# Output stores moved from the sync queue to the scalar queue in a GNN layer kernel

A Trainium2 kernel in raw Bass, reviewed for correctness before it was run.

## The reference

~~~python
import numpy as np
import jax
import jax.numpy as jnp
def _softmax(x, axis=-1):
    return jax.nn.softmax(x, axis=axis)
def _gelu(x):
    return jax.nn.gelu(x, approximate=True)
def _silu(x):
    return jax.nn.silu(x)
def _sigmoid(x):
    return jax.nn.sigmoid(x)
def _layernorm(x, axis=-1, eps=1e-05):
    m = jnp.mean(x, axis=axis, keepdims=True)
    v = jnp.var(x, axis=axis, keepdims=True)
    return (x - m) / jnp.sqrt(v + eps)
def _scatter_add(tgt, idx, src, axis=0):
    return tgt.at[idx].add(src)
def _segment_sum(src, seg, n):
    return jax.ops.segment_sum(src, seg, n)
kernel_name = 'mk_gnn_preln_d1_gnn_r8_25a263'
def setup_inputs(seed: int=0):
    np.random.seed(seed)
    _w = jnp.asarray
    def _rec_inputs():
        import jax
        import jax.numpy as jnp
        _gk = jax.random.key(seed)
        x = -0.0001006 + 1 * jax.random.normal(jax.random.fold_in(_gk, 1), (6250, 96), jnp.float32)
        _s = jax.random.randint(jax.random.fold_in(_gk, 2), (100000,), 0, 6250, jnp.int32)
        _d = jax.random.randint(jax.random.fold_in(_gk, 3), (100000,), 0, 6250, jnp.int32)
        _loop = jnp.arange(6250, dtype=jnp.int32)
        src = jnp.concatenate([_s, _d, _loop])
        dst = jnp.concatenate([_d, _s, _loop])
        _o = jnp.argsort(dst, stable=True)
        src = src[_o]
        dst = dst[_o]
        edge_attr_96 = -4.21973e-05 + 0.999841 * jax.random.normal(jax.random.fold_in(_gk, 12), (206250, 96), jnp.float32)
        return (x, src, dst, edge_attr_96)
    x, src, dst, edge_attr_96 = _rec_inputs()
    def _L0_gnn_setup():
        import jax, jax.numpy as jnp
        import numpy as np
        N_NODES = 6250
        N_EDGES = 100000
        EMB = 96
        HID = 2 * EMB
        key = jax.random.key(seed)
        ks = jax.random.split(key, 8)
        h = jax.random.normal(ks[0], (N_NODES, EMB), dtype=jnp.float32)
        edge_attr = jax.random.normal(ks[1], (N_EDGES, EMB), dtype=jnp.float32)
        src = jax.random.randint(ks[2], (N_EDGES,), 0, N_NODES, dtype=jnp.int32)
        dst = jax.random.randint(ks[3], (N_EDGES,), 0, N_NODES, dtype=jnp.int32)
        W1 = jax.random.normal(ks[4], (EMB, HID), dtype=jnp.float32) * (1.0 / np.sqrt(EMB))
        b1 = jnp.zeros((HID,), dtype=jnp.float32)
        W2 = jax.random.normal(ks[5], (HID, EMB), dtype=jnp.float32) * (1.0 / np.sqrt(HID))
        b2 = jnp.zeros((EMB,), dtype=jnp.float32)
        eps = jnp.zeros((1,), dtype=jnp.float32)
        return {'h': h, 'edge_attr': edge_attr, 'src': src, 'dst': dst, 'W1': W1, 'b1': b1, 'W2': W2, 'b2': b2, 'eps': eps}
    _L0_gnn_all = _L0_gnn_setup()
    _L0_gnn_in = {k: v for k, v in _L0_gnn_all.items() if k in ('W1', 'b1', 'W2', 'b2', 'eps')}
    del _L0_gnn_all
    return {'x': x, 'src': src, 'dst': dst, 'edge_attr_96': edge_attr_96, 'L0_gnn_W1': _L0_gnn_in['W1'], 'L0_gnn_b1': _L0_gnn_in['b1'], 'L0_gnn_W2': _L0_gnn_in['W2'], 'L0_gnn_b2': _L0_gnn_in['b2'], 'L0_gnn_eps': _L0_gnn_in['eps']}
def reference(x, src, dst, edge_attr_96, L0_gnn_W1, L0_gnn_b1, L0_gnn_W2, L0_gnn_b2, L0_gnn_eps):
    import jax
    import jax.numpy as jnp
    def _L0_gnn_ref(h, edge_attr, src, dst, W1, b1, W2, b2, eps):
        import jax, jax.numpy as jnp
        import numpy as np
        N_NODES = 6250
        N_EDGES = 100000
        EMB = 96
        HID = 2 * EMB
        m = h[src] + edge_attr
        aggr = jax.ops.segment_sum(m, dst, num_segments=N_NODES)
        hidden = jax.nn.relu(aggr @ W1 + b1)
        mlp_out = hidden @ W2 + b2
        out = (1.0 + eps[0]) * h + mlp_out
        return out
    h = jnp.maximum(_layernorm(x, axis=-1), 0.0)
    x = x + _L0_gnn_ref(h, edge_attr_96, src, dst, L0_gnn_W1, L0_gnn_b1, L0_gnn_W2, L0_gnn_b2, L0_gnn_eps)
    return x
_drawn_inputs = setup_inputs
def setup_inputs(seed=0):
    import zlib
    import numpy as np
    out = dict(_drawn_inputs(seed))
    spreads = {'L0_gnn_b1': (0.0, 0.8), 'L0_gnn_b2': (0.0, 0.8)}
    factors = {}
    for name, (base, spread) in spreads.items():
        noise = np.random.default_rng([zlib.crc32(name.encode()), seed]).standard_normal(out[name].shape)
        drawn = base * np.exp(spread * noise) if base else spread * noise
        out[name] = jnp.asarray(drawn.astype(out[name].dtype))
    for name, factor in factors.items():
        out[name] = (out[name] * factor).astype(out[name].dtype)
    return out
~~~

## The kernel before

This version passed the check below.

Parts that the change does not touch are left out, as marked.

~~~python
from contextlib import ExitStack
import concourse.bass as bass
from concourse import mybir
F32 = mybir.dt.float32
I32 = mybir.dt.int32
F16 = mybir.dt.float16
ALU = mybir.AluOpType
ACT = mybir.ActivationFunctionType
AX_X = mybir.AxisListType.X
P = 128
STEP = 32
TILE_NODES = 2
TPB = P // TILE_NODES
CHUNK = 16
CHUNKS = TPB // CHUNK
OCT = 8
OCTS = TPB // OCT
GROUP = 32
GROUPS = P // GROUP
GT = 10
TURN = 3
OBS = 4
WINS = 3
WINDOW = P // STEP
SPREAD = 64
SCALE = 4096.0
EDGES_AFTER = 2
RELU_AFTER = 4
SLOTS_AFTER = (10, 2, 0, 6, 10, 8, 4, 9)
SLOTS_FIRST = 0
GATHERED = 5
ATTACHED = (12, 20, 26, 32, 40)
TAIL_CUTS = (8, 18, 34)
FETCH_ROWS = 12
SOURCES_AT = (12, 20, 26)
STORE_LAG = 7
KEYS_AFTER = 24
DEVIATION_AT = (15, 24)
SCALAR_H = 46
RES_FIRST = 40
RES_ROWS = 8
def build(nc, x, src, dst, edge, w1, b1, w2, b2, eps, out):
    N, C = x.shape
    E = src.shape[0]
    H = w1.shape[1] // C
    NT = -(-N // P)
    NM = NT - GATHERED
    NLAST = N - (NT - 1) * P
    ZW = NT * TILE_NODES
    UNDER_H = NT - GROUPS * GT
    SAMPLES = -(-E // STEP)
    PAIRS = -(-NT // 2)
    MPAIRS = -(-NM // 2)
    GE = P * GT
    ELAST = E - GE
    GCOLS = PAIRS * 2 * GROUPS
    assert 0 < UNDER_H < GROUPS * GT and RES_FIRST == GROUPS * GT
    SLOT_CUTS = [sum(SLOTS_AFTER[:o]) for o in range(OCTS + 1)]
    assert SLOT_CUTS[OCTS] == NT
    assert ZW % 2 == 0 and NT <= SPREAD and len(ATTACHED) == GATHERED and not any(a % 2 for a in ATTACHED) and ATTACHED[-1] <= NM - 3
    DP = 126
    DW = 1632
    DK = DW // STEP
    DREST = E - DP * DW
    assert 0 < DREST < DW and DW % STEP == 0 and P * DK >= SAMPLES + WINDOW
    LASTROW = SAMPLES
    MAXR = -(-SAMPLES // 4) + 1
    HALF = 24
    FAR = 32767
    OUT_AT = P
    GATHERED_OUT_AT = 2 * P
    TURN_AT = 2 * P
    with ExitStack() as ctx:
        def sb(name, shape, dt=F32):
            return ctx.enter_context(nc.sbuf_tensor(name, shape, dt))
        def pb(name, shape, dt=F32):
            return ctx.enter_context(nc.psum_tensor(name, shape, dt))
        def sem(name):
            return ctx.enter_context(nc.semaphore(name))
        keys_dram = nc.dram_tensor("packed_keys", [P * DK, STEP * 2], I32).ap()
        h_dram = nc.dram_tensor("h_rows", [NT * P, 2 * C], F16).ap()
# ... lines 82 to 119 left out
        D = scratch[0][:, 0:DW + 1]
        S = scratch[1][:, 0:DW]
# ... lines 122 to 126 left out
        CONSTS_AT = 6 * NT + 2 * GCOLS
# ... lines 128 to 134 left out
        SH = PAIRS + 1
# ... lines 136 to 180 left out
        hid = sb("hid", [C + 1, H, P])
        ob = [sb(f"ob{k}", [P, C]) for k in range(OBS)]
        gather_agg = sb("gather_agg", [P, C])
        gather_aggT = sb("gather_aggT", [C, P])
        gather_hid = sb("gather_hid", [C + 1, H, P])
        gather_ob = sb("gather_ob", [P, C])
        zeros = sb("zeros", [P, P], F16)
        spare = sb("spare", [P, 1])
# ... lines 189 to 218 left out
        spread_done = sem("spread_done")
        tab_ready = sem("tab_ready")
        need_ready = sem("need_ready")
        spread_read = sem("spread_read")
# ... lines 223 to 253 left out
        out_done = sem("out_done")
        out_ready = sem("out_ready")
        out_stored = [sem(f"out_stored{k}") for k in range(OBS)]
        first_rel = sem("first_rel")
        first_hot = sem("first_hot")
# ... lines 259 to 268 left out
        gather_out_done = sem("gather_out_done")
        gather_out_ready = sem("gather_out_ready")
        gather_stored = sem("gather_stored")
        g_start = sem("g_start")
        g_row = sem("g_row_chain")
# ... lines 274 to 290 left out
        g_hid = sem("g_hid_ready")
        g_out_done = sem("g_out_done")
        g_out_ready = sem("g_out_ready")
        g_stored = sem("g_out_stored")
        ROWS = [slice(0, HALF), slice(HALF, NT)]
        THIRDS = [slice(0, 16), slice(16, 32), slice(32, NT)]
        RES = [(RES_FIRST, NT)] + [(t, t + RES_ROWS) for t in range(0, RES_FIRST, RES_ROWS)]
        def all_stored(engine):
            for k in range(OBS):
                engine.wait_ge(out_stored[k], 16 * len(range(k, NM, OBS)))
            engine.wait_ge(gather_stored, 16 * GATHERED)
        def edges_after(b):
            return EDGES_AFTER if b else 1
        def attached(b):
            return ATTACHED.index(b) if b in ATTACHED else None
        RUNS = []
        for b in range(NM):
            RUNS.append(b)
            if b in ATTACHED:
                RUNS.append(NM + ATTACHED.index(b))
        def run_of(b):
            return RUNS.index(b)
        def runs_until(b):
            return RUNS.index(b) + 1
        def gathered_buffer(j):
            return (j + 1) % 2
        def edge_rows(b):
            return edges[run_of(b) % TURN]
        block = ctx.enter_context(nc.Block())
        @block.sync
        def _(sp):
            sp.wait_ge(d_clear, 1)
            sp.dma_start(D[0:DP, :], bass.AP(dst.tensor, 0, [[DW, DP], [1, DW + 1]])).then_inc(d_in, 16)
            sp.dma_start(D[DP:DP + 1, 0:DREST], dst[DP * DW:E].rearrange("(o k) -> o k", o=1)).then_inc(d_in, 16)
            sp.wait_ge(s_clear, 1)
            sp.dma_start(S[0:DP, :], src[0:DP * DW].rearrange("(p k) -> p k", k=DW)).then_inc(s_in, 16)
            sp.dma_start(S[DP:DP + 1, 0:DREST], src[DP * DW:E].rearrange("(o k) -> o k", o=1)).then_inc(s_in, 16)
            sp.dma_start(x_sb[:, 0:HALF, :], x[0:HALF * P, :].rearrange("(t p) c -> p t c", p=P)).then_inc(x_in[0], 16)
            sp.dma_start(x_sb[:, HALF:NT - 1, :], x[HALF * P:(NT - 1) * P, :].rearrange("(t p) c -> p t c", p=P)).then_inc(x_in[1], 16)
            sp.wait_ge(x_clear, 1)
            sp.dma_start(x_sb[0:NLAST, NT - 1, :], x[(NT - 1) * P:N, :]).then_inc(x_in[1], 16)
            sp.wait_ge(words_ready, 1)
            sp.wait_ge(lows_ready, 1)
            sp.dma_start(keys_dram.rearrange("(p k) e -> p (k e)", p=P), packed.rearrange("p e two -> p (e two)")).then_inc(keys_stored, 16)
            with nc.allow_non_contiguous_dma(reason="bias of 192 values to columns"):
                sp.dma_start(b1_sb[:, :], b1.rearrange("(j c) -> c j", c=C)).then_inc(w_in, 16)
            sp.dma_start(w1_sb[:, :, :], w1.rearrange("k (j c) -> k j c", c=C)).then_inc(w_in, 16)
            sp.dma_start(w2_sb[0:C, :, :], w2.rearrange("(j k) c -> k j c", k=C)).then_inc(w_in, 16)
            sp.dma_start(w2_sb[C:C + 1, 0, :], b2.rearrange("(o c) -> o c", o=1)).then_inc(w_in, 16)
            sp.dma_start(eps_sb[:, :], eps.partition_broadcast(P)).then_inc(w_in, 16)
            def load(s):
                starts = []
                for g in range(GROUPS):
                    at = RUNS[s] * GROUPS + g
                    starts.append(sp.value_load(e_tab[0:1, at:at + 1], min_val=0, max_val=ELAST))
                    sp.dma_start(dst_sb[s % TURN][:, g, :], dst[bass.ds(starts[g], GE)].rearrange("(p t) -> p t", t=GT)).then_inc(ids_in[s % TURN], 16)
                for g in range(GROUPS):
                    sp.dma_start(edges[s % TURN][:, g, :, :], edge[bass.ds(starts[g], GE), :].rearrange("(p t) c -> p t c", t=GT)).then_inc(edges_in[s % TURN], 16)
            def load_sources(j):
                for g in range(GROUPS):
                    at = (NM + j) * GROUPS + g
                    e0 = sp.value_load(e_tab[0:1, at:at + 1], min_val=0, max_val=ELAST)
                    sp.dma_start(gather_src[:, j, g, :], src[bass.ds(e0, GE)].rearrange("(p t) -> p t", t=GT)).then_inc(gather_src_in[j], 16)
            def store_h(k):
                t0, t1 = ROWS[k].start, ROWS[k].stop
                sp.wait_ge(hl_ready, k + 1)
                sp.dma_start(h_dram[t0 * P:t1 * P, :].rearrange("(t p) c -> p t c", p=P), hl[:, t0:t1, :]).then_inc(h_stored, 16)
            def store(b):
                rows = min(P, N - b * P)
                sp.wait_ge(out_ready, b + 1)
                sp.dma_start(out[b * P:b * P + rows, :], ob[b % OBS][0:rows, :]).then_inc(out_stored[b % OBS], 16)
            def store_gathered(j):
                b = NM + j
                rows = min(P, N - b * P)
                sp.wait_ge(gather_out_ready, j + 1)
                sp.dma_start(out[b * P:b * P + rows, :], gather_ob[0:rows, :]).then_inc(gather_stored, 16)
            sp.wait_ge(tab_ready, 1)
            load(0)
            load(1)
            load(2)
            store_h(0)
            for s in range(TURN, NT):
                sp.wait_ge(edges_done, s - TURN + 1)
                load(s)
                if s == TURN:
                    load_sources(0)
                    store_h(1)
                if s == TURN + 1:
                    load_sources(1)
                if RUNS[s] >= NM:
                    continue
                b = RUNS[s]
                if b in SOURCES_AT:
                    load_sources(SOURCES_AT.index(b) + 2)
                if b >= STORE_LAG:
                    store(b - STORE_LAG)
                if attached(b - STORE_LAG) is not None:
                    store_gathered(attached(b - STORE_LAG))
            for b in range(NM - STORE_LAG, NM + 1):
                if attached(b) is not None and b >= NM - 1:
                    store_gathered(attached(b))
                if b == NM:
                    continue
                store(b)
                if attached(b) is not None and b < NM - 1:
                    store_gathered(attached(b))
            sp.wait_ge(need_ready, 1)
            passes = sp.value_load(need_i[0:1, 3:4], min_val=1, max_val=MAXR)
            all_stored(sp)
            at = sp.alloc_register("edge_row")
            total_passes = sp.alloc_register("sync_passes")
            sp.reg_mov(total_passes, 0)
            value = sp.alloc_register("sync_wait_value")
            def reached(signal, count):
                sp.reg_mov(value, count)
                sp.wait_ge(need_ready, 1)
                sp.wait_ge(signal, value)
            def general_block(b, rows):
                with sp.Fori(0, passes) as r:
                    n = sp.snap(total_passes, min_val=0, max_val=NT * MAXR)
                    reached(g_edges_done, n)
                    for g in range(GROUPS):
                        e0 = sp.value_load(e_gen[0:1, bass.ds(b * GROUPS + g, 1)], min_val=0, max_val=ELAST)
                        sp.reg_mov(at, e0 + r * GE)
                        sp.reg_alu(at, at, ELAST, ALU.min)
                        e1 = sp.snap(at, min_val=0, max_val=ELAST)
                        sp.dma_start(dst_sb[0][:, g, :], dst[bass.ds(e1, GE)].rearrange("(p t) -> p t", t=GT)).then_inc(g_ids_in, 16)
                        sp.dma_start(edges[0][:, g, :, :], edge[bass.ds(e1, GE), :].rearrange("(p t) c -> p t c", t=GT)).then_inc(g_edges_in, 16)
                    sp.reg_add(total_passes, total_passes, 1)
                reached(g_out_ready, b + 1)
                sp.dma_start(out[bass.ds(b * P, rows), :], ob[0][0:rows, :]).then_inc(g_stored, 16)
                reached(g_stored, (b + 1) * 16)
            with sp.If(passes > 1):
                with sp.Fori(0, NT - 1) as b:
                    general_block(b, P)
                general_block(NT - 1, NLAST)
        @block.gpsimd
        def _(pool):
            nc.gpsimd.iota(iota_i[:, :], [[1, P]], base=0, channel_multiplier=0).then_inc(iotas, 1)
            nc.gpsimd.iota(diff_i[:, :], [[1, P]], base=0, channel_multiplier=-1).then_inc(iotas, 1)
            nc.gpsimd.iota(z_marks_i[:, :], [[1, NT], [SPREAD, TILE_NODES]], base=0, channel_multiplier=0).then_inc(iotas, 1)
            nc.gpsimd.iota(base_i[:, :], [[SPREAD * TILE_NODES * P, PAIRS]], base=0, channel_multiplier=SPREAD * TILE_NODES).then_inc(iotas, 1)
            nc.gpsimd.iota(gbase_i[:, :], [[GROUP, GCOLS]], base=0, channel_multiplier=0).then_inc(iotas, 1)
            nc.gpsimd.iota(place_i[:, :], [[1, GT]], base=0, channel_multiplier=GT).then_inc(iotas, 1)
            nc.gpsimd.memset(ones[:, :], 1.0).then_inc(iotas, 1)
            pool.wait_ge(iotas, 7)
            nc.gpsimd.tensor_copy(gbase[:, :], gbase_i[:, :])
            nc.gpsimd.tensor_copy(place[:, :], place_i[:, :])
            nc.gpsimd.tensor_copy(base[:, :], base_i[:, :]).then_inc(bases_ready, 1)
            pool.wait_ge(bases_ready, 1)
            def window(index, to, done):
                nc.gpsimd.indirect_dma_start(out=to[:, :, :].rearrange("p e two -> p (e two)"), out_offset=None, in_=keys_dram,
                                             in_offset=bass.IndirectOffsetOnAxis(ap=index, axis=0)).then_inc(done, 16)
            def fetch(q):
                if q >= WINS:
                    pool.wait_ge(turned, q - WINS + 1)
                window(row_i[:, q:q + 1], win[q % WINS], win_in[q % WINS])
            pool.wait_ge(hist_done, 1)
            pool.wait_ge(words_ready, 1)
            nc.gpsimd.tensor_tensor(steps, D[0:DP + 1, 1:DW + 1], D[0:DP + 1, 0:DW], ALU.subtract).then_inc(steps_ready, 1)
            pool.wait_ge(row_ready, 1)
            pool.wait_ge(keys_stored, 16)
            for q in range(WINS):
                fetch(q)
            pool.wait_ge(w_in, 16 * 5)
            nc.gpsimd.tensor_scalar(eps_sb[:, :], eps_sb[:, :], 1.0, None, ALU.add).then_inc(eps_ready, 1)
            fetch(WINS)
            fetch(WINS + 1)
            pool.wait_ge(h_stored, 32)
            def gather_row(r):
                j, at = r // (GROUPS * GT), r % (GROUPS * GT)
                if j == 0:
                    if at == GROUPS * GT - UNDER_H:
# ... lines 464 to 477 left out
            for r in range(GATHERED * GROUPS * GT):
                if r and r % FETCH_ROWS == 0 and fetched < MPAIRS:
                    fetch(fetched)
                    fetched += 1
# ... lines 482 to 494 left out
            ROW_OPS = 2
            def general_block(b):
# ... lines 497 to 499 left out
                with pool.Fori(0, passes) as r:
                    n = pool.snap(total_passes, min_val=0, max_val=NT * MAXR)
                    nc.gpsimd.memset(spare[:, :], 0.0).then_inc(g_row, 1)
                    reached(g_row, n * (ROW_OPS + 1) + 1)
                    nc.gpsimd.tensor_scalar(xrow[:, :], xrow[:, :], 4.0, float(LASTROW), ALU.add, ALU.min).then_inc(g_row, 1)
                    reached(g_row, n * (ROW_OPS + 1) + 2)
                    nc.gpsimd.tensor_copy(xrow_i[:, :], xrow[:, :]).then_inc(g_row, 1)
# ... lines 507 to 517 left out
        def _(v):
# ... lines 519 to 612 left out
            chain(nc.vector.tensor_scalar(e_raw[:, :], oct_ps[:, 0, 0:GCOLS], float(STEP), None, ALU.mult))
            nc.vector.tensor_scalar(e_tab[:, :], e_raw[:, :], float(ELAST), None, ALU.min).then_inc(tab_ready, 1)
            nc.vector.tensor_copy(reach_row[:, :], key_ps[0:1, 2 * P:3 * P]).then_inc(spread_read, 1)
            chain(moments(26, 32))
# ... lines 617 to 628 left out
            def passes_needed():
                v.wait_ge(spread_read, 2)
                nc.vector.tensor_scalar(row[:, :], row[:, :], keep[:, 0:1], None, ALU.mult)
                chain(nc.vector.tensor_scalar(e_raw[:, :], e_raw[:, :], keep[:, 0:1], None, ALU.mult))
                nc.vector.tensor_scalar(e_gen[:, :], e_raw[:, :], float(ELAST), None, ALU.min)
                chain(nc.vector.tensor_tensor(span[:, 0:GCOLS - 1], ends[:, 1:GCOLS], span[:, 0:GCOLS - 1], ALU.subtract))
                nc.vector.tensor_reduce(need[:, 1:2], span[:, 0:GCOLS - 1], AX_X, ALU.max)
# ... lines 636 to 644 left out
                chain(nc.vector.tensor_tensor(need[:, 0:1], need[:, 0:1], need[:, 1:2], ALU.max))
                nc.vector.tensor_scalar(need_i[:, 3:4], need[:, 0:1], float(MAXR), None, ALU.min).then_inc(need_ready, 1)
            def residual(piece):
                rows = slice(*RES[piece])
                if piece == 0:
                    v.wait_ge(eps_ready, 1)
                    v.wait_ge(hl_ready, 2)
                nc.vector.scalar_tensor_tensor(x_sb[:, rows, :], h_sb[:, rows, :], eps_sb[:, 0:1], x_sb[:, rows, :],
                                               ALU.mult, ALU.add).then_inc(res_ready, 1)
            def keep_sorted():
# ... lines 655 to 687 left out
            def finish(b):
                v.wait_ge(out_done, b + 1)
                if b < RES_FIRST:
                    v.wait_ge(res_ready, 2 + b // RES_ROWS)
                if b >= OBS:
                    v.wait_ge(out_stored[b % OBS], 16 * (b // OBS))
                nc.vector.tensor_tensor(ob[b % OBS][:, :], x_sb[:, b, :], mlp_ps[:, OUT_AT:OUT_AT + C], ALU.add).then_inc(out_ready, 1)
            def gathered_hots(j):
                s = run_of(NM + j)
# ... lines 697 to 717 left out
            def finish_gathered(j):
                v.wait_ge(gather_out_done, j + 1)
                if j >= 1:
                    v.wait_ge(gather_stored, 16 * j)
                nc.vector.tensor_tensor(gather_ob[:, :], x_sb[:, NM + j, :], mlp_ps[:, GATHERED_OUT_AT:GATHERED_OUT_AT + C], ALU.add).then_inc(gather_out_ready, 1)
            for b in range(NM):
                if b == 1:
# ... lines 725 to 728 left out
                chunk(b, 0)
                if attached(b - 1) is not None:
                    join_gathered(attached(b - 1))
                if b == 0:
                    normal(2)
                    rest_of_h()
                    first_hots()
                if b == 2:
                    keep_sorted()
                if b % 2 == 0 and b // 2 + 1 < MPAIRS:
                    pick(b // 2 + 1)
                chunk(b, 1)
                if 1 <= b < NM - 1 and attached(b) is None:
                    edge_hots(b + 1)
                if attached(b) is not None:
                    gathered_hots(attached(b))
                if b >= 4:
                    finish(b - 4)
                if attached(b - 3) is not None:
                    finish_gathered(attached(b - 3))
                if b >= 2:
                    next_join(b - 2)
                if b == 1:
                    low_part(1)
                for c in range(2, CHUNKS):
                    chunk(b, c)
                    if (b == 0 or attached(b) is not None) and c == CHUNKS - 1:
                        edge_hots(b + 1)
                if 2 <= b < 2 + len(RES):
                    residual(b - 2)
            passes_needed()
            finish(NM - 4)
            if attached(NM - 3) is not None:
                finish_gathered(attached(NM - 3))
            next_join(NM - 2)
            finish(NM - 3)
# ... lines 765 to 776 left out
            REL_OPS = 4
            def general_block(b):
# ... lines 779 to 806 left out
                reached(g_out_done, b + 1)
                nc.vector.tensor_tensor(ob[0][:, :], x_sb[:, bass.ds(b, 1), :].rearrange("p o c -> p (o c)"),
                                        mlp_ps[:, OUT_AT:OUT_AT + C], ALU.add).then_inc(g_out_ready, 1)
            with v.If(passes > 1):
# ... lines 811 to 814 left out
        def _(act):
            def copy_keys(out, first, tiles):
                return nc.scalar.activation(
                    out[:, :, 0:tiles, :],
                    key_ps[:, 0:2 * P].rearrange("p (a t o) -> p a t o", a=2, o=1)[:, :, first:first + tiles, :].broadcast_to([P, 2, tiles, 2]),
                    ACT.Copy)
            def next_keys(q):
                act.wait_ge(turned, q + 1)
                if q >= 2:
                    act.wait_ge(z_ready, (2 * q - 2) * CHUNKS)
                copy_keys(key2[q % 2], 0, 2 * TPB).then_inc(key_read, 1)
            def read_octet(k, o):
                return nc.scalar.activation(
                    adj[k][:, :, 2 * OCT * o:2 * OCT * (o + 1)].rearrange("p h (t q) -> p t h q", q=2),
                    oct_ps[:, o % 2, :].rearrange("p (t w) -> p t w", w=P)[:, :, 0:ZW].rearrange("p t (h q) -> p t h q", q=2),
                    ACT.Copy, scale=1.0 / SCALE)
            def take_turned(to, at, scale):
                return nc.scalar.activation(to[:, :], key_ps[0:C, at:at + P], ACT.Copy, scale=scale)
            def relu(to, at):
                for j in range(H):
                    last = nc.scalar.activation(to[0:C, j, :], key_ps[0:C, at + P * j:at + P * (j + 1)], ACT.Relu, bias=b1_sb[:, j:j + 1])
                return last
            act.wait_ge(split_ready, 1)
            nc.scalar.activation(packed_lo, S_lo.rearrange("p (e o) -> p e o", o=1).broadcast_to([P, DW, 2]), ACT.Copy).then_inc(lows_ready, 1)
            def deviation(k):
                act.wait_ge(var_ready, k + 1)
                nc.scalar.activation(rstd[:, THIRDS[k]], stat[:, 2, THIRDS[k]], ACT.Sqrt).then_inc(std_ready, 1)
            def high_part(k):
                act.wait_ge(h_ready, k + 1)
                if k == 1:
                    act.wait_ge(h_rest, 1)
                nc.scalar.activation(hl[:, ROWS[k], 0:C], h_sb[:, ROWS[k], :], ACT.Copy, scale=SCALE).then_inc(high_ready, 1)
            deviation(0)
            act.wait_ge(falls_clear, 1)
            act.wait_ge(steps_ready, 1)
            nc.scalar.activation(steps.bitcast(F32), steps, ACT.Relu, scale=-1.0, accum_out=falls[:, 0:1]).then_inc(falls_ready, 1)
            for t in range(SCALAR_H):
                if t in DEVIATION_AT:
                    deviation(DEVIATION_AT.index(t) + 1)
                for k in range(3):
                    if t == THIRDS[k].start:
                        act.wait_ge(norm_ready, k + 1)
                last = nc.scalar.activation(h_sb[:, t, :], x_sb[:, t, :], ACT.Relu, bias=shift[:, t:t + 1], scale=rstd[:, t:t + 1])
                if t + 1 == HALF:
                    last.then_inc(h_ready, 1)
                if t + 1 == KEYS_AFTER:
                    next_keys(0)
                if t + 1 == HALF:
                    high_part(0)
            last.then_inc(h_ready, 1)
            high_part(1)
            act.wait_ge(w_in, 16 * 5)
            def next_turned(n):
                act.wait_ge(aggT_done, n + 1)
                take_turned(aggT, TURN_AT, 1.0).then_inc(aggT_ready, 1)
            def next_relu(n):
                act.wait_ge(hid_done, n + 1)
                if n >= 1:
                    act.wait_ge(out_done, n)
                relu(hid, TURN_AT).then_inc(hid_ready, 1)
            def next_hots(b):
                act.wait_ge(narrow_ready, b)
                if b >= 2:
                    act.wait_ge(edges_done, runs_until(b - 2))
                nc.scalar.activation(hot[b % 2][:, :, :], hot16[:, :, :], ACT.Copy).then_inc(hot_ready, 1)
            def gathered_hots(j):
                act.wait_ge(gather_narrow, j + 1)
                if j >= 1:
                    act.wait_ge(edges_done, runs_until(NM + j - 1))
                nc.scalar.activation(gather_hot[:, :, :], gather_hot16[:, :, :], ACT.Copy, scale=SCALE).then_inc(gather_wide, 1)
            for b in range(NM):
                here, behind = attached(b), attached(b - 1)
                for o in range(OCTS):
                    act.wait_ge(oct_done, b * OCTS + (o + 1))
                    read_octet(b % 2, o).then_inc(oct_read, 1)
                    if o == edges_after(b):
                        if b >= 2:
                            act.wait_ge(aggT_done, b - 1)
                        if b % 2 == 0 and b // 2 + 1 < MPAIRS:
                            next_keys(b // 2 + 1)
                        if behind is not None:
                            act.wait_ge(gather_aggT_done, behind + 1)
                            take_turned(gather_aggT, 0, 1.0 / SCALE).then_inc(gather_aggT_ready, 1)
                        if b >= 2:
                            next_turned(b - 2)
                        if here is not None:
                            gathered_hots(here)
                        if 1 <= b < NM - 1:
                            next_hots(b + 1)
                    if o == RELU_AFTER:
                        if b >= 2:
                            next_relu(b - 2)
                        if behind is not None:
                            act.wait_ge(gather_hid_done, behind + 1)
                            relu(gather_hid, 0).then_inc(gather_hid_ready, 1)
                if b == 0:
                    next_hots(1)
            for n in range(NM - 2, NM):
                next_turned(n)
                next_relu(n)
            act.wait_ge(need_ready, 1)
            passes = act.value_load(need_i[0:1, 3:4], min_val=1, max_val=MAXR)
            total_passes = act.alloc_register("scalar_passes")
            act.reg_mov(total_passes, 0)
            def general_block(b, half):
                with act.Fori(0, passes):
                    n = act.snap(total_passes, min_val=0, max_val=NT * MAXR)
                    act.wait_ge(g_turned, n + 1)
                    act.wait_ge(g_z, n * CHUNKS)
                    copy_keys(key2[0], TPB * half, TPB).then_inc(g_key_read, 1)
                    act.wait_ge(g_slots_done, n)
                    for o in range(OCTS):
                        act.wait_ge(g_oct_done, n * OCTS + (o + 1))
                        read_octet(0, o).then_inc(g_oct_read, 1)
                    act.reg_add(total_passes, total_passes, 1)
                act.wait_ge(g_aggT_done, b + 1)
                take_turned(aggT, TURN_AT, 1.0).then_inc(g_aggT, 1)
                act.wait_ge(g_hid_done, b + 1)
                relu(hid, TURN_AT).then_inc(g_hid, 1)
            with act.If(passes > 1):
                all_stored(act)
                with act.Fori(0, PAIRS - 1) as q:
                    general_block(q * 2, 0)
                    general_block(q * 2 + 1, 1)
                general_block(NT - 1, 0)
        @block.tensor
        def _(pe):
            pe.wait_ge(consts, 1)
            pe.wait_ge(sample_hot, 1)
            for k in range(DK):
                last = nc.tensor.matmul(key_ps[:, 0:PAIRS], slo[:, k, :], shi[:, k, 0:PAIRS], start=(k == 0), stop=(k == DK - 1))
            last.then_inc(hist_done, 1)
            pe.wait_ge(hist_ready, 1)
            nc.tensor.matmul(key_ps[0:PAIRS, P:2 * P], hist[:, :], ones[:, :], start=True, stop=True).then_inc(total_done, 1)
            pe.wait_ge(total_ready, 1)
            for a, tri in ((0, below), (1, upto)):
                nc.tensor.matmul(mlp_ps[:, PAIRS * a:PAIRS * (a + 1)], tri, hist[:, :], start=True, stop=False)
                last = nc.tensor.matmul(mlp_ps[:, PAIRS * a:PAIRS * (a + 1)], total, below[0:PAIRS, 0:PAIRS], start=False, stop=True)
            last.then_inc(cnt_done, 1)
            pe.wait_ge(picked_ready, 1)
            for a in range(2):
                nc.tensor.matmul(oct_ps[:, 0, 512 * a:512 * a + GCOLS], ones[:, :], picked[:, a, :, :].rearrange("p q k -> p (q k)"), start=True, stop=True)
            nc.tensor.transpose(key_ps[0:1, 2 * P:3 * P], reach1[:, :], ident[:, :]).then_inc(spread_done, 1)
            def turn_keys(k, w):
                nc.tensor.matmul(key_ps[:, 0:P], keyT[k][:, :], ident16[:, :], start=True, stop=True)
                return nc.tensor.matmul(key_ps[:, P:2 * P], win_lo[w], ident16[:, :], start=True, stop=True)
            def octet(o):
                for t in range(OCT):
                    at = OCT * (o % 2) + t
                    last = nc.tensor.matmul(oct_ps[:, o % 2, P * t:P * t + ZW], lo_hot[o // 2][:, at, :], z[o // 2][:, at, :], start=True, stop=True)
                return last
            def sum_edges(rows, hots, sums, fresh):
                for t in range(GT):
                    for g in range(GROUPS):
                        last = nc.tensor.matmul(sums[GROUP * g:GROUP * (g + 1), :], hots[:, g * GT + t, :], rows[:, g, t, :],
                                                start=fresh and t == 0, stop=False, skip_group_check=True)
                return last
            def sum_gathered_rows(rows, hots, sums):
                for t in range(GT):
                    for g in range(GROUPS):
                        nc.tensor.matmul(sums[GROUP * g:GROUP * (g + 1), :], hots[:, g * GT + t, :], rows[:, g, t, :],
                                         start=False, stop=False, skip_group_check=True)
            def sum_slots(buf, h0, h1):
                for h in range(h0, h1):
                    last = nc.tensor.matmul(agg_ps[buf][:, 0:2 * C], adj[buf][:, h, :], hl[:, h, :], start=False, stop=(h == NT - 1),
                                            skip_group_check=True)
                return last
            def turn_sums():
# ... lines 983 to 1009 left out
            def output_free(n):
                if n >= 1:
                    pe.wait_ge(out_ready, n)
                else:
                    pe.wait_ge(keep_ready, 1)
            def next_project(n):
                pe.wait_ge(hid_ready, n + 1)
                output_free(n)
                if attached(n) is not None:
                    pe.wait_ge(gather_out_ready, attached(n) + 1)
                project(hid, OUT_AT).then_inc(out_done, 1)
            pe.wait_ge(spread_read, 2)
            for b in range(NM):
                here, behind = attached(b), attached(b - 1)
                for o in range(OCTS):
                    if o % 2 == 0:
# ... lines 1026 to 1029 left out
                    if o == edges_after(b):
                        if b >= 3:
                            pe.wait_ge(hid_ready, b - 2)
                        if attached(b - 2) is not None:
                            pe.wait_ge(gather_hid_ready, attached(b - 2) + 1)
                        if b % 2 == 0 and b // 2 + 1 < MPAIRS:
                            next_keys(b // 2 + 1)
                        if behind is not None:
                            pe.wait_ge(gather_agg_read, behind + 1)
                            turn_gathered().then_inc(gather_aggT_done, 1)
# ... lines 1040 to 1047 left out
                        sum_edges(edge_rows(b), hot[b % 2], agg_ps[b % 2][:, 0:C], True).then_inc(edges_done, 1)
                        if here is not None:
                            k, s = gathered_buffer(here), run_of(NM + here)
                            pe.wait_ge(gather_narrow, here + 1)
# ... lines 1052 to 1055 left out
                            sum_edges(edge_rows(NM + here), gather_hot, agg_ps[b % 2][:, 2 * C:3 * C], False).then_inc(edges_done, 1)
                        if b % 2 == 0 and b // 2 + 1 < MPAIRS:
                            pe.wait_ge(key_read, b // 2 + 2)
                        if behind is not None:
                            pe.wait_ge(aggT_ready, b - 1)
                            pe.wait_ge(gather_aggT_ready, behind + 1)
                            hidden(gather_aggT, 0).then_inc(gather_hid_done, 1)
                        if b >= 2:
                            next_hidden(b - 2)
                        if attached(b - 2) is not None:
                            output_free(b - 3)
                            project(gather_hid, GATHERED_OUT_AT).then_inc(gather_out_done, 1)
                        if b >= 3:
                            next_project(b - 3)
                    if b >= 1 and SLOTS_AFTER[o]:
                        if o == SLOTS_FIRST:
                            pe.wait_ge(oct_read, b * OCTS)
                            if behind is not None:
                                pe.wait_ge(gather_agg_read, behind + 1)
                        if b == 1 and SLOT_CUTS[o] < HALF:
                            pe.wait_ge(hl_ready, 1 if SLOT_CUTS[o + 1] <= HALF else 2)
                        elif b == 1:
# ... lines 1078 to 1130 left out
_INS = ["x", "src", "dst", "edge_attr_96", "L0_gnn_W1", "L0_gnn_b1", "L0_gnn_W2", "L0_gnn_b2", "L0_gnn_eps"]
def kernel(**inputs):
# ... lines 1133 to 1137 left out
    for name in _INS:
        a = np.ascontiguousarray(inputs[name])
        arrays[f"in_{name}"] = a
        args.append(nc.dram_tensor(f"in_{name}", a.shape, mybir.dt.from_np(a.dtype), kind="ExternalInput").ap())
    out = nc.dram_tensor("out", inputs["x"].shape, F32, kind="ExternalOutput").ap()
# ... lines 1143 to 1146 left out
~~~

## The change

The change takes the output stores of the main blocks and of the attached gathered blocks off the sync engine and issues them from the scalar engine. The sync engine then streams edge rows, ids and source indices without the output stores between them, so a late output block no longer holds back the next load. In the loop the scalar engine issues the store of block b-7 at the end of trip b. The last seven blocks are stored after the final turn and relu steps, with the same semaphores and buffers as before.

~~~diff
--- before.py
+++ after.py
@@ -354,18 +354,8 @@
             def store_h(k):
                 t0, t1 = ROWS[k].start, ROWS[k].stop
                 sp.wait_ge(hl_ready, k + 1)
                 sp.dma_start(h_dram[t0 * P:t1 * P, :].rearrange("(t p) c -> p t c", p=P), hl[:, t0:t1, :]).then_inc(h_stored, 16)
-            def store(b):
-                rows = min(P, N - b * P)
-                sp.wait_ge(out_ready, b + 1)
-                sp.dma_start(out[b * P:b * P + rows, :], ob[b % OBS][0:rows, :]).then_inc(out_stored[b % OBS], 16)
-            def store_gathered(j):
-                b = NM + j
-                rows = min(P, N - b * P)
-                sp.wait_ge(gather_out_ready, j + 1)
-                sp.dma_start(out[b * P:b * P + rows, :], gather_ob[0:rows, :]).then_inc(gather_stored, 16)
-            sp.wait_ge(tab_ready, 1)
             load(0)
             load(1)
             load(2)
             store_h(0)
@@ -381,20 +371,8 @@
                     continue
                 b = RUNS[s]
                 if b in SOURCES_AT:
                     load_sources(SOURCES_AT.index(b) + 2)
-                if b >= STORE_LAG:
-                    store(b - STORE_LAG)
-                if attached(b - STORE_LAG) is not None:
-                    store_gathered(attached(b - STORE_LAG))
-            for b in range(NM - STORE_LAG, NM + 1):
-                if attached(b) is not None and b >= NM - 1:
-                    store_gathered(attached(b))
-                if b == NM:
-                    continue
-                store(b)
-                if attached(b) is not None and b < NM - 1:
-                    store_gathered(attached(b))
             sp.wait_ge(need_ready, 1)
             passes = sp.value_load(need_i[0:1, 3:4], min_val=1, max_val=MAXR)
             all_stored(sp)
             at = sp.alloc_register("edge_row")
@@ -881,8 +859,18 @@
                 act.wait_ge(gather_narrow, j + 1)
                 if j >= 1:
                     act.wait_ge(edges_done, runs_until(NM + j - 1))
                 nc.scalar.activation(gather_hot[:, :, :], gather_hot16[:, :, :], ACT.Copy, scale=SCALE).then_inc(gather_wide, 1)
+            def store(b):
+                rows = min(P, N - b * P)
+                act.wait_ge(out_ready, b + 1)
+                nc.scalar.dma_start(out[b * P:b * P + rows, :], ob[b % OBS][0:rows, :]).then_inc(out_stored[b % OBS], 16)
+            def store_gathered(j):
+                b = NM + j
+                rows = min(P, N - b * P)
+                act.wait_ge(gather_out_ready, j + 1)
+                nc.scalar.dma_start(out[b * P:b * P + rows, :], gather_ob[0:rows, :]).then_inc(gather_stored, 16)
+            act.wait_ge(tab_ready, 1)
             for b in range(NM):
                 here, behind = attached(b), attached(b - 1)
                 for o in range(OCTS):
                     act.wait_ge(oct_done, b * OCTS + (o + 1))
@@ -908,11 +896,19 @@
                             act.wait_ge(gather_hid_done, behind + 1)
                             relu(gather_hid, 0).then_inc(gather_hid_ready, 1)
                 if b == 0:
                     next_hots(1)
+                if b >= STORE_LAG:
+                    store(b - STORE_LAG)
+                if attached(b - STORE_LAG) is not None:
+                    store_gathered(attached(b - STORE_LAG))
             for n in range(NM - 2, NM):
                 next_turned(n)
                 next_relu(n)
+            for b in range(NM - STORE_LAG, NM):
+                store(b)
+                if attached(b) is not None:
+                    store_gathered(attached(b))
             act.wait_ge(need_ready, 1)
             passes = act.value_load(need_i[0:1, 3:4], min_val=1, max_val=MAXR)
             total_passes = act.alloc_register("scalar_passes")
             act.reg_mov(total_passes, 0)
~~~

## The check

The check is the build for the chip, then a run in the instruction-level simulator with its race detector on. The run must end, and the outputs must be finite and agree with the reference within bounds. The ways it can end:

A. it passes
B. a data race: two accesses to the same memory (SBUF, PSUM or DRAM) that nothing orders, a PSUM bank conflict among them
C. a semaphore race: a wait that different increments can meet, or an increment or clear that is not ordered with a wait and can change what the wait sees
D. deadlock or hang: instructions wait on each other for ever, whether the build finds the cycle, the simulator stops, or the run times out
E. NaN or inf turns up in an output or on the way
F. wrong values: finite, but they differ from the reference by more than the check allows
G. a read of memory that was never written or still holds another tile's data, or an access out of bounds
H. the build refuses the kernel: no space, an operand or instruction that the hardware rules do not allow, or a check of the builder such as low-precision accumulation
I. the chip stops the program with an error

## The review, before the run

**Edge-start table `e_tab` (least trusted).** The Vector engine writes it with `nc.vector.tensor_scalar(e_tab[:, :], e_raw[:, :], float(ELAST), None, ALU.min).then_inc(tab_ready, 1)`. The sync engine reads it in `load(s)` through `sp.value_load(e_tab[0:1, at:at + 1], min_val=0, max_val=ELAST)`. The only order between them was `sp.wait_ge(tab_ready, 1)` just before `load(0)`. The change removes that line and adds `act.wait_ge(tab_ready, 1)` on the scalar engine, which never reads `e_tab`.

The last waits on sync before `load(0)` are now `words_ready` and `lows_ready`. Those say that the packed keys are built, not that the table is. The table needs much more: `total_done`, `cnt_done`, the picks, a matmul into `oct_ps`, then `e_raw`. Layer-norm moments appear to be interleaved too, since `moments(26, 32)` follows the table.

After the key store, sync issues only five small weight loads. It very probably reaches `value_load` while `e_tab` is unwritten. The NaN fill read as an integer lies outside 0..ELAST, where ELAST = 206250 - 1280 = 204970. That value becomes the dynamic offset of `dst[bass.ds(starts[g], GE)]`, so the access leaves the tensor. If sync happened to arrive after the write, the pair would still be unordered and the race detector could report it.

**Tail of the scalar stream.** There is a second, independent fault. NT = 49 and NM = 44. In-loop stores end at trip 43 with `store(36)`. The scalar engine then runs `next_turned` and `next_relu` for 42 and 43 before `store(37)`.
- `next_relu(43)` waits `out_done >= 43`, so project(42) must finish.
- project(42) calls `output_free(42)`, which waits `out_ready >= 42`, so `finish(41)` must finish.
- `finish(41)` waits `out_stored[1] >= 16 * 10`, the stores 1, 5, ..., 37.
- `store(37)` stands behind `next_relu(43)` in the scalar program.

This is a closed cycle, so the kernel would hang near the end if it got that far. The sync engine had no such dependency when it issued the store. The elided PE tail could escape this only by bypassing `next_project`.

**In-loop stores.** Vector trip b runs `finish(b - 4)` and needs `store(b - 8)`, which the scalar engine issues at the end of trip b-1. The scalar wait for `store(b - 7)` needs `finish(b - 7)` from Vector trip b-3. There is no cycle here.

**Gathered stores.** `finish_gathered(j)` runs in Vector trip ATTACHED[j]+3, that is 23, 29, 35 and 43 for j = 1..4. The previous stores are issued at the ends of trips 19, 27, 33 and 39. These are safe. The tail loop covers block 40, so all five gathered stores are issued.

**Counts.** Each main block is stored once: 0..36 in the loop and 37..43 after it. `all_stored` expects 11 stores per buffer (16 * 11) and 16 * 5 gathered, which matches. The waits in `all_stored(sp)` and `all_stored(act)` remain valid.

**Buffers and shapes.** Each `ob` and `gather_ob` store waits for its producer, and reuse waits for the store's semaphore. Rows are still cut with `min(P, N - b * P)`. A plain same-dtype copy is legal from the scalar queue. Output regions are disjoint, and the arithmetic is untouched.

**Which comes first.** The table read happens at startup and the tail cycle is hundreds of instructions later, so the table decides the first failure. The likely form is a read of unwritten memory that yields an out-of-range offset. An unordered-access report is the close alternative.

Chances: A 1%, B 35%, C 1%, D 13%, E 1%, F 1%, G 44%, H 1%, I 3%.

Forecast: G.

## The result

The version read memory that it had not written, or went out of bounds.

~~~text
RuntimeError: Attempt to read data for sbuf tensor e_tab (id: 41) accessed memory that's uninitialized
~~~

## The repair

A later version passed the same check. Against the failing version:

~~~diff
--- before.py
+++ after.py
@@ -27,19 +27,19 @@
 EDGES_AFTER = 2
 RELU_AFTER = 4
 SLOTS_AFTER = (10, 2, 0, 6, 10, 8, 4, 9)
 SLOTS_FIRST = 0
 GATHERED = 5
 ATTACHED = (12, 20, 26, 32, 40)
 TAIL_CUTS = (8, 18, 34)
 FETCH_ROWS = 12
 SOURCES_AT = (12, 20, 26)
-STORE_LAG = 7
+STORE_LAG = 5
 KEYS_AFTER = 24
 DEVIATION_AT = (15, 24)
 SCALAR_H = 46
 RES_FIRST = 40
 RES_ROWS = 8
 def build(nc, x, src, dst, edge, w1, b1, w2, b2, eps, out):
     N, C = x.shape
     E = src.shape[0]
     H = w1.shape[1] // C
@@ -349,18 +349,19 @@
             def load_sources(j):
                 for g in range(GROUPS):
                     at = (NM + j) * GROUPS + g
                     e0 = sp.value_load(e_tab[0:1, at:at + 1], min_val=0, max_val=ELAST)
                     sp.dma_start(gather_src[:, j, g, :], src[bass.ds(e0, GE)].rearrange("(p t) -> p t", t=GT)).then_inc(gather_src_in[j], 16)
             def store_h(k):
                 t0, t1 = ROWS[k].start, ROWS[k].stop
                 sp.wait_ge(hl_ready, k + 1)
                 sp.dma_start(h_dram[t0 * P:t1 * P, :].rearrange("(t p) c -> p t c", p=P), hl[:, t0:t1, :]).then_inc(h_stored, 16)
+            sp.wait_ge(tab_ready, 1)
             load(0)
             load(1)
             load(2)
             store_h(0)
             for s in range(TURN, NT):
                 sp.wait_ge(edges_done, s - TURN + 1)
                 load(s)
                 if s == TURN:
                     load_sources(0)
@@ -863,19 +864,18 @@
             def store(b):
                 rows = min(P, N - b * P)
                 act.wait_ge(out_ready, b + 1)
                 nc.scalar.dma_start(out[b * P:b * P + rows, :], ob[b % OBS][0:rows, :]).then_inc(out_stored[b % OBS], 16)
             def store_gathered(j):
                 b = NM + j
                 rows = min(P, N - b * P)
                 act.wait_ge(gather_out_ready, j + 1)
                 nc.scalar.dma_start(out[b * P:b * P + rows, :], gather_ob[0:rows, :]).then_inc(gather_stored, 16)
-            act.wait_ge(tab_ready, 1)
             for b in range(NM):
                 here, behind = attached(b), attached(b - 1)
                 for o in range(OCTS):
                     act.wait_ge(oct_done, b * OCTS + (o + 1))
                     read_octet(b % 2, o).then_inc(oct_read, 1)
                     if o == edges_after(b):
                         if b >= 2:
                             act.wait_ge(aggT_done, b - 1)
                         if b % 2 == 0 and b // 2 + 1 < MPAIRS:
~~~

## Which parts matter

Each of these was run through the same check:

- only the part of the repair at lines 36 to 36 (from `STORE_LAG = 7`) of the failing version: read memory that it had not written, or went out of bounds, as before
- only the part of the repair at lines 358 to 358 (from `load(0)`) of the failing version: deadlocked ("DeadlockException: Deadlock detected! / simulate(): machine quiescent with 42 timeline(s) still parked — deadlock: /   core 0 I-10115: parked on SemWait { wait: SyncWait { sync_type: semaphore, id: 164, ant_name: Some("aggT_done"), wait_mode: sem_ge_imm, wait_value: Some(44), wait_reg: None }, receive_overhead_ns: 8 }")
- only the part of the repair at lines 872 to 872 (from `act.wait_ge(tab_ready, 1)`) of the failing version: read memory that it had not written, or went out of bounds, as before
- the repair without its part at lines 36 to 36 (from `STORE_LAG = 7`) of the failing version: deadlocked ("DeadlockException: Deadlock detected! / simulate(): machine quiescent with 42 timeline(s) still parked — deadlock: /   core 0 I-10114: parked on SemWait { wait: SyncWait { sync_type: semaphore, id: 164, ant_name: Some("aggT_done"), wait_mode: sem_ge_imm, wait_value: Some(44), wait_reg: None }, receive_overhead_ns: 8 }")
- the repair without its part at lines 358 to 358 (from `load(0)`) of the failing version: read memory that it had not written, or went out of bounds, as before
- the repair without its part at lines 872 to 872 (from `act.wait_ge(tab_ready, 1)`) of the failing version: passed the check

## Why

The fault is a lost wait between the Vector engine and the sync engine. Vector writes the table of edge starts with `nc.vector.tensor_scalar(e_tab[:, :], e_raw[:, :], float(ELAST), None, ALU.min).then_inc(tab_ready, 1)`. Sync reads it in `load(s)` through `sp.value_load(e_tab[0:1, at:at + 1], min_val=0, max_val=ELAST)`.

Before the change, `sp.wait_ge(tab_ready, 1)` stood just ahead of `load(0)`, directly under the two store functions. The change removed it along with them and put `act.wait_ge(tab_ready, 1)` in the scalar program. That orders the scalar engine's later work after the write and does nothing for sync's `load(0)`.

Sync's last wait before `load(0)` is now on `lows_ready`, which concerns the packed keys. The weight loads behind it are only issued, not waited for. The table comes at the end of a long chain of histogram matmuls, picks and a matmul into `oct_ps`. Sync reached `value_load` before Vector had written the table, and the tool reported a read of `e_tab` that was "uninitialized". It stopped at the read itself, so no bad offset was ever used.

The repair line that cures this is `sp.wait_ge(tab_ready, 1)` before `load(0)`. It is a true order, since the increment sits on the instruction that writes the table. It also covers the later `load` and `load_sources` calls in the same stream. The repair without this line still reads unwritten memory.

Removing `act.wait_ge(tab_ready, 1)` is not part of the cure. Alone it changes nothing, and the repair without that removal passed.

`STORE_LAG = 5` cures a second fault that the first one hid. With only the sync wait restored, the kernel deadlocked on `aggT_done` at 44. The only printed wait with that value is `next_turned(43)` on the scalar engine (n + 1 = 44).

In the scalar program the loop ends at trip 43 with `store(36)`. Then come `next_turned` and `next_relu` for 42 and 43, and only after them `store(37)`. On Vector, `finish(41)` waits for `out_stored[1]` to reach 16 * 10, and the tenth store of that buffer (1, 5, ..., 37) is `store(37)`. So Vector waits for a store that stands behind the scalar engine's own wait.

The closing link, from `finish(41)` to the 44th `aggT_done`, runs through tail lines of Vector and Tensor that are left out. The likely form is that Vector's join of block 43 follows `finish(41)`.

With a lag of 5, trip 43 issues `store(38)`, so stores 37 and 38 leave before the scalar tail. `finish(41)` and `finish(42)` can then proceed. `finish(43)` needs `store(39)`, which follows `next_relu(43)`. That relu needs `out_done` at 43, hence `finish(41)`, and not `finish(43)`. In the loop, the end of trip b now waits for `finish(b - 5)`, which Vector runs in trip b - 1, and the runs with this lag and the sync wait passed.

The runs show that the sync wait and the lag of 5 together suffice and that neither suffices alone. They do not show whether a lag of 6 would pass, and they do not name the engine of the parked instruction.

## On a chip

Yes: the Trainium skill's architecture overview ("The Big Picture") says the engines are independent and ordered only by semaphores, so sync could read whatever bytes lay in `e_tab`, load the wrong edge rows or form an invalid DMA address. How the chip would treat a value outside `min_val` and `max_val` is not shown. With that fault gone, the shown deadlock comes from the code's own waits and would be expected to hang a chip as well.

## The review in hindsight

The forecast was right in both letter and cause. The deciding step was to ask what the removed `sp.wait_ge(tab_ready, 1)` had ordered, and to see that its replacement stood on an engine "which never reads `e_tab`". The review then listed what sync still waits for before `load(0)` and found nothing that implies the table is written.

It also found the second fault before any run, by counting that `finish(41)` needs `store(37)` and that this store stands behind the scalar tail. The runs with the sync wait restored deadlocked there.

Two details differ from the runs. The review closed the cycle at `next_relu(43)` through `out_done`, which holds by the printed waits if the tail uses `next_project`. The reported wait is `aggT_done` at 44, which matches `next_turned(43)`, one call earlier. The lines that would show that earlier link are left out, so it could only be partly traced.

It also expected an out-of-range offset as the likely form, while the tool objected to the unwritten read itself.

## What to carry to other kernels

When work moves from one engine to another, list every wait that leaves with it and ask which later reads on the old engine that wait was guarding. A wait holds back only the program it stands in, so the same wait on another engine protects the first only by way of a later signal that the first waits for before its read.

Then place the moved waits in the new engine's code order and count buffer reuse in the tail. A store issued after the loop can stand behind a wait that needs that very store, and an earlier failure can hide such a cycle.
